# A change to a kernel

A Trainium2 kernel in Tile for eight cores. Each change is traced through the code before it is run; then its result is given, and at the end why.

## The inputs

From the reference program:

~~~python
kernel_name = 'mk_vit_tower_d1_tok_img1024_r4_361add'
~~~

The reference program's inputs, by name, type and shape, before any split over the cores:

~~~text
x: bfloat16 [16, 1, 1024, 256]
L0_tok_W1: bfloat16 [256, 128]
L0_tok_b1: bfloat16 [128]
L0_tok_W2: bfloat16 [128, 1]
L0_tok_b2: bfloat16 [1]
L0_attn_W_k: bfloat16 [256, 256]
L0_attn_W_v: bfloat16 [256, 256]
L0_attn_W_q: bfloat16 [256, 256]
L0_ffn_W1: bfloat16 [8, 1024, 256]
L0_ffn_b1: bfloat16 [8, 1024]
L0_ffn_W2: bfloat16 [8, 256, 1024]
L0_ffn_b2: bfloat16 [8, 256]
~~~

## The kernel

This version passes the check below.

~~~python
import concourse.bass as bass
import concourse.tile as tile
from concourse import mybir
from concourse.libnrt import PhysicalAddress, get_dma_mask_from_physical, logical_to_physical_core_id
from concourse.masks import make_identity
F32 = mybir.dt.float32
BF = mybir.dt.bfloat16
AF = mybir.ActivationFunctionType
OP = mybir.AluOpType
ET = mybir.EngineType
T = 16
D = 256
NH = 16
HW = 1024
def input_shard_spec():
    c = ("core_a", "core_b", "hbm")
    return {
        "x": (None, None, c, None),
        "L0_ffn_W1": (c, None, None),
        "L0_ffn_b1": (c, None),
        "L0_ffn_W2": (c, None, None),
        "L0_ffn_b2": (c, None),
    }
def kernel(tc, ins, outs):
    nc = tc.nc
    x = ins["x"]
    out = outs[0]
    PE, ACT, DVE, POOL = nc.tensor, nc.scalar, nc.vector, nc.gpsimd
    BATCHES = [(0, 2), (2, 4)] + [(u, u + 1) for u in range(4, T)]
    GROUPS = [(0, 2), (2, 4), (4, 6)] + [(u, u + 1) for u in range(6, T)]
    from contextlib import ExitStack
    with ExitStack() as es:
        es.enter_context(nc.allow_low_precision(reason="bf16 state and activations"))
        cp = es.enter_context(tc.sbuf_pool(name="const", bufs=1))
        sp = es.enter_context(tc.sbuf_pool(name="state", bufs=2))
        wp = es.enter_context(tc.sbuf_pool(name="work", bufs=2))
        xs = cp.tile([128, T, D], BF, name="xs")
        xv = x[:, 0, :, :].rearrange("t b d -> b t d")
        wn = cp.tile([128, 3, 2, D], BF, name="wn")
        w1 = cp.tile([128, 8, D], BF, name="w1")
        w2 = cp.tile([128, 2, 1024], BF, name="w2")
        b1 = cp.tile([128, 8], BF, name="b1")
        b2 = cp.tile([1, D], BF, name="b2")
        def ldx(eng, i):
            eng.dma_start(out=xs[:, 4 * i:4 * i + 4, :], in_=xv[:, 4 * i:4 * i + 4, :])
        def ldw(eng, i):
            nm = ("L0_attn_W_k", "L0_attn_W_q", "L0_attn_W_v")[i]
            eng.dma_start(out=wn[:, i], in_=ins[nm][:, :].rearrange("(c p) d -> p c d", p=128))
        ident = cp.tile([128, 128], BF, name="ident")
        nident = cp.tile([128, 128], BF, name="nident")
        eps = cp.tile([128, 1], F32, name="eps")
        sel = cp.tile([128, 128], BF, name="sel")
        mhalf = cp.tile([128, 4], F32, name="mhalf")
        scr = cp.tile([128, 1], F32, name="scr")
        wT = cp.tile([128, 2, 3 * D], BF, name="wT")
        xT = cp.tile([128, 2, T * 128], BF, name="xT")
        cdiag = cp.tile([128, 128], BF, name="cdiag")
        coff = cp.tile([128, 128], BF, name="coff")
        dg = cp.tile([128, T, 128], BF, name="dg")
        sd = cp.tile([128, T], F32, name="sd")
        wr = cp.tile([128, 2, 3 * D], BF, name="wr")
        qs = cp.tile([128, T, D], BF, name="qs")
        kn = cp.tile([128, T, D], BF, name="kn")
        mr = cp.tile([128, 2 * D], BF, name="mr")
        mg = cp.tile([128, 2 * D], BF, name="mg")
        cg = cp.tile([128, D], BF, name="cg")
        mall = cp.tile([128, 8, 2 * D], BF, name="mall")
        call = cp.tile([128, 8, D], BF, name="call")
        ybuf = cp.tile([128, T, D], BF, name="ybuf")
        recv = cp.tile([128, 7, T, D], BF, name="recv")
        hbuf = cp.tile([128, T, D], BF, name="hbuf")
        st = cp.tile([128, T, 6], F32, name="st")
        mv = cp.tile([128, T, 2], F32, name="mv")
        rs = cp.tile([128, T], F32, name="rs")
        ks = cp.tile([128, T, 32], F32, name="ks")
        st2 = cp.tile([128, T, 6], F32, name="st2")
        mv2 = cp.tile([128, T, 2], F32, name="mv2")
        ve2 = cp.tile([128, T], F32, name="ve2")
        rs2 = cp.tile([128, T], F32, name="rs2")
        w2T = cp.tile([128, 8, D], BF, name="w2T")
        kb = cp.tile([128, T, D], BF, name="kb")
        kr = cp.tile([128, T, 32], BF, name="kr")
        clo = cp.tile([1, D], BF, name="clo")
        groups = [list(range(8))]
        es.enter_context(tc.manual_schedule(engines={ET.PE, ET.Activation, ET.DVE, ET.Pool}))
        for i in range(2):
            nc.sync.dma_start(out=xs[:, 2 * i:2 * i + 2, :], in_=xv[:, 2 * i:2 * i + 2, :])
        ldw(nc.scalar, 0)
        ldx(nc.scalar, 1)
        ldw(nc.sync, 2)
        ldw(nc.sync, 1)
        ldx(nc.sync, 2)
        ldx(nc.sync, 3)
        nc.sync.dma_start(out=w2[:], in_=ins["L0_ffn_W2"][0].rearrange("(c p) o -> p c o", p=128))
        nc.sync.dma_start(out=w1[:], in_=ins["L0_ffn_W1"][0].rearrange("(c p) d -> p c d", p=128))
        nc.sync.dma_start(out=b1[:], in_=ins["L0_ffn_b1"][0].rearrange("(c p) -> p c", p=128))
        nc.sync.dma_start(out=b2[:], in_=ins["L0_ffn_b2"][:, :])
        DVE.memset(eps[:], 1e-5)
        ACT.activation(scr[:], eps[:], AF.Sqrt)
        make_identity(nc, ident[:])
        DVE.tensor_scalar(nident[:], ident[:], -1.0, None, OP.mult)
        POOL.memset(coff[:], -1.0 / D)
        DVE.tensor_tensor(cdiag[:], ident[:], coff[:], OP.add)
        POOL.memset(sel[:], 0.0)
        POOL.memset(sel[0:2, :], 1.0)
        POOL.memset(mhalf[:], -0.5)
        POOL.memset(cg[:], 0.0)
        def rstt(b):
            DVE.scalar_tensor_tensor(ks[:, 4 * b:4 * b + 4, :], sd[:, 4 * b:4 * b + 4].unsqueeze(2).broadcast_to([128, 4, 32]), 1e-6, ks[:, 4 * b:4 * b + 4, :], OP.mult, OP.add)
        def rrec(b, t0=0, t1=4):
            DVE.reciprocal(kr[:, 4 * b + t0:4 * b + t1, :].rearrange("p t n -> p (t n)"), ks[:, 4 * b + t0:4 * b + t1, :].rearrange("p t n -> p (t n)"))
        def recipk(b):
            rstt(b)
            rrec(b)
        def knmul(b):
            DVE.tensor_tensor(
                kn[:, 4 * b:4 * b + 4, :].rearrange("p t (c j n) -> p (t c) j n", c=2, j=8),
                kb[:, 4 * b:4 * b + 4, :].rearrange("p t (c j n) -> p (t c) j n", c=2, j=8),
                kr[:, 4 * b:4 * b + 4, :].rearrange("p t (c n) -> p (t c) n", c=2).unsqueeze(2).broadcast_to([128, 8, 8, NH]),
                OP.mult)
        def diag(t, eng):
            if eng is POOL:
                POOL.tensor_tensor(dg[:, t, :], nident[:], sd[:, t:t + 1].broadcast_to([128, 128]), OP.mult)
            elif eng is ACT:
                ACT.activation(dg[:, t, :], nident[:], AF.Copy, scale=sd[:, t:t + 1])
            else:
                DVE.tensor_scalar(dg[:, t, :], nident[:], sd[:, t:t + 1], None, OP.mult)
        p1 = es.enter_context(tc.psum_pool(name="p1", bufs=1))
        def bank(name):
            return p1.tile([128, 512], F32, name=name)
        rot = {"a": 0, "b": 0}
        ROT = {"a": ("A0", "A1", "z"), "b": ("sqp", "qp", "pt", "dps0")}
        def rbank(r):
            rot[r] += 1
            return bank(ROT[r][(rot[r] - 1) % len(ROT[r])])
        def bfv(t):
            return t[:].bitcast(BF)
        if True:
            POOLSQ = (0, 1, 3, 5)
            ACTSQ = (2, 7)
            pks = {}
            sqs = {}
            wps = {}
            def wtr(m):
                wps[m] = bfv(rbank("a"))[:, 0:512].rearrange("p (a c b) -> p a c b", a=2, c=2)
                for kc in range(2):
                    for c in range(2):
                        PE.transpose(wps[m][:, kc, c, :], wn[:, m, c, kc * 128:(kc + 1) * 128], ident[:])
            def wcp(m, kc, eng):
                o_ = wr[:, kc, m * D:(m + 1) * D].rearrange("p (c j n) -> p c j n", c=2, j=8)
                i_ = wps[m][:, kc].rearrange("p c (n j) -> p c j n", j=8)
                (ACT.copy if eng is ACT else DVE.tensor_copy)(o_, i_)
            def wcen(m):
                p = rbank("b")[:].rearrange("p (a c) -> p a c", a=2)
                for kc in range(2):
                    for k2 in range(2):
                        PE.matmul(p[:, kc, :], (cdiag if k2 == kc else coff)[:], wr[:, k2, m * D:(m + 1) * D], start=k2 == 0, stop=k2 == 1)
                wps[m] = p
            def wfin(m):
                ACT.copy(wT[:, :, m * D:(m + 1) * D], wps[m])
            def m_trans0(nm, u):
                p = bfv(bank(nm)).rearrange("p (u c h i) -> p u c h i", u=2, c=2, h=2)
                for v in range(2):
                    for c in range(2):
                        for hc in range(2):
                            PE.transpose(p[:, v, c, hc, :], w2[:, hc, (2 * (u + v) + c) * 128:(2 * (u + v) + c + 1) * 128], ident[:])
                wps[10 + u] = p
            def m_tcopy(u, eng=None):
                v = u % 2
                (DVE.tensor_copy if eng is DVE else ACT.copy)(w2T[:, 2 * u:2 * u + 2, :].rearrange("p c (h o) -> p c h o", h=2), wps[10 + u - v][:, v])
            def stats(u):
                for t in (2 * u, 2 * u + 1):
                    DVE.bn_stats(st[:, t, :], xs[:, t, :])
            def aggr(u):
                for t in (2 * u, 2 * u + 1):
                    DVE.bn_aggr(mv[:, t, :], st[:, t, :])
            def stdv(b):
                ACT.activation(sd[:, 4 * b:4 * b + 4], mv[:, 4 * b:4 * b + 4, 1], AF.Sqrt, bias=eps[:, 0:1])
            pts0 = {}
            def xtr(u):
                pts0[u] = bfv(rbank("a"))[:, 0:512].rearrange("p (a c b) -> p a c b", a=2, c=2)
                for i in range(2):
                    for kc in range(2):
                        PE.transpose(pts0[u][:, i, kc, :], xs[:, 2 * u + i, kc * 128:(kc + 1) * 128], ident[:])
            def xcp(u, eng):
                o_ = xT[:, :, 2 * u * 128:(2 * u + 2) * 128].rearrange("p k (i b) -> p i k b", i=2)
                (ACT.copy if eng is ACT else DVE.tensor_copy)(o_, pts0[u])
            def kproj(u):
                pk = rbank("b")[:].rearrange("p (a c) -> p a c", a=2)
                for i in range(2):
                    t = 2 * u + i
                    for kc in range(2):
                        PE.matmul(pk[:, i, :], xT[:, kc, t * 128:(t + 1) * 128], wT[:, kc, 0:D], start=kc == 0, stop=kc == 1)
                pks[u] = pk
            def kcopy(u):
                ACT.copy(kb[:, 2 * u:2 * u + 2, :], pks[u])
                sqs[u] = hbuf[:, 2 * u:2 * u + 2, :]
                kv = kb[:, 2 * u:2 * u + 2, :]
                if u in ACTSQ:
                    ACT.activation(sqs[u], pks[u], AF.Square)
                else:
                    if u in POOLSQ:
                        POOL.tensor_tensor(sqs[u], kv, kv, OP.mult)
            def dsq(u):
                kv = kb[:, 2 * u:2 * u + 2, :]
                DVE.tensor_tensor(sqs[u], kv, kv, OP.mult)
            kps = {}
            def kred(b):
                kp = rbank("a")[:, 0:128]
                for i in range(2):
                    sv = sqs[2 * b + i].rearrange("p t (c j n) -> p j t c n", c=2, j=8)
                    for j in range(8):
                        PE.matmul(kp[:, i * 64:(i + 1) * 64].rearrange("p (t c n) -> p t c n", t=2, c=2), ident[:], sv[:, j], start=j == 0 and i == 0, stop=j == 7, skip_group_check=True)
                kps[b] = kp
            def ksqrt(b):
                ACT.activation(ks[:, 4 * b:4 * b + 4, :].rearrange("p t n -> p (t n)"), kps[b], AF.Sqrt)
            warm = bank("dps1")
            def fill2(n):
                w = bank("A0")
                for i in range(n):
                    PE.matmul(w[:, 0:128], ident[:], nident[:], start=True, stop=True, skip_group_check=True)
            def fill(n):
                for i in range(n):
                    PE.matmul(warm[:, 0:128], ident[:], nident[:], start=True, stop=True, skip_group_check=True)
            fill(14)
            xtr(0)
            stats(0)
            xcp(0, DVE)
            wtr(0)
            wcp(0, 0, ACT)
            wcp(0, 1, DVE)
            xtr(1)
            fill(2)
            xcp(1, DVE)
            wcen(0)
            wfin(0)
            aggr(0)
            xtr(2)
            xcp(2, DVE)
            wtr(2)
            wcp(2, 0, ACT)
            wcp(2, 1, ACT)
            kproj(0)
            kcopy(0)
            stats(1)
            for u in range(1, 8):
                if u == 4:
                    aggr(2)
                    aggr(3)
                if u == 5:
                    aggr(4)
                    aggr(5)
                if u + 2 < 8:
                    xtr(u + 2)
                    xcp(u + 2, DVE)
                if u == 2:
                    wtr(1)
                    aggr(1)
                if u == 3:
                    wcen(2)
                    wcp(1, 0, ACT)
                    wcp(1, 1, ACT)
                    stdv(0)
                kproj(u)
                kcopy(u)
                if u == 3:
                    wfin(2)
                    kred(0)
                if u == 4:
                    ksqrt(0)
                    wcen(1)
                    stats(5)
                if u == 5:
                    wfin(1)
                    recipk(0)
                if u <= 3:
                    stats(u + 1)
                if u == 4:
                    for t in (1, 2, 3):
                        diag(t, POOL)
                if u == 6:
                    DVE.reciprocal(rs[:, 0:4], sd[:, 0:4])
                    dsq(4)
                    kred(1)
                    dsq(6)
            knmul(0)
            stdv(1)
            stdv(2)
            ksqrt(1)
            kred(2)
            ksqrt(2)
            kred(3)
            ksqrt(3)
            for t in range(4, 8):
                diag(t, POOL)
        S = [None, None]
        Q = {}
        dps = {}
        def bj(ap):
            return ap.rearrange("p (j n) -> p j n", j=8).unsqueeze(2).broadcast_to([128, 8, 8, NH])
        def v4(ap):
            return ap.rearrange("p (j i n) -> p j i n", j=8, i=8)
        def vproj(t):
            for h in range(2):
                d = bank(f"dps{h}")[:, 0:128]
                for kc in range(2):
                    PE.matmul(d, xT[:, kc, t * 128:(t + 1) * 128], wT[:, kc, 2 * D + h * 128:2 * D + (h + 1) * 128], start=kc == 0, stop=(kc == 1 and t == 0), skip_group_check=True)
                dps[t, h] = d
        qp = {}
        def qproj(u):
            p = bank("qp")[:].rearrange("p (a c) -> p a c", a=2)
            for i in range(2):
                t = 2 * u + i
                for kc in range(2):
                    PE.matmul(p[:, i, :], xT[:, kc, t * 128:(t + 1) * 128], wT[:, kc, D:2 * D], start=kc == 0, stop=kc == 1)
            qp[u] = p
        def qcopy(u):
            for i in range(2):
                t = 2 * u + i
                if u == 0:
                    DVE.tensor_scalar(qs[:, t, :], qp[u][:, i, :], rs[:, t:t + 1], None, OP.mult)
                else:
                    ACT.activation(qs[:, t, :], qp[u][:, i, :], AF.Copy, scale=rs[:, t:t + 1])
        sqp = {}
        sls = {}
        def qred(t, h):
            if h == 0:
                sqp[t] = bank("qp" if t == T - 1 else "sqp")[:, 0:D]
            for j in range(8):
                PE.matmul(sqp[t][:, h * 128:(h + 1) * 128], ident[:], Q[t, h][:, j * 128:(j + 1) * 128], start=(h == 0 and j == 0), stop=j == 7, skip_group_check=True)
        def sqv(t):
            return sqp[t].rearrange("p (c i n) -> p c i n", c=2, i=8)
        def silu_a(t):
            sl = wp.tile([128, D], BF, name="sl")
            ACT.activation(sl[:].rearrange("p (c n i) -> p c i n", c=2, i=8), sqv(t), AF.Silu)
            sls[t] = [sl]
        def silu_b(t):
            sc = wp.tile([128, D], BF, name="sc")
            ACT.copy(sc[:].rearrange("p (c n i) -> p c i n", c=2, i=8), sqv(t))
            sls[t].append(sc)
        def silu(t):
            silu_a(t)
            silu_b(t)
        os_ = {}
        def post_o(t):
            os_[t] = wp.tile([128, D], BF, name="o")
            DVE.tensor_tensor(os_[t][:], sls[t][0][:], sls[t][1][:], OP.mult)
        def post_h(t):
            DVE.tensor_tensor(hbuf[:, t, :], os_[t][:], xs[:, t, :], OP.add)
        def post_s(t):
            DVE.bn_stats(st2[:, t, :], hbuf[:, t, :])
        def post_a(t):
            DVE.bn_aggr(mv2[:, t, :], st2[:, t, :])
        def group_of(t):
            for (a, b) in GROUPS:
                if a <= t < b:
                    return a, b
        def post_v(t):
            a, b = group_of(t)
            if t == b - 1:
                DVE.tensor_scalar(ve2[:, a:b], mv2[:, a:b, 1], 1e-5, None, OP.add)
                power(a, b)
        def power(a, b):
            POOL.tensor_tensor(rs2[:, a:b], ve2[:, a:b], mhalf[:, 0:b - a], OP.pow)
        def power4(b):
            POOL.tensor_tensor(rs[:, 4 * b:4 * b + 4], sd[:, 4 * b:4 * b + 4], mhalf[:], OP.pow)
        hns = {}
        pts = {}
        hTs = {}
        zs = {}
        def hnorm(t, eng):
            hn = wp.tile([128, 128], BF, name="hn", bufs=4)
            if eng is DVE:
                DVE.tensor_scalar(hn[:], ident[:], rs2[:, t:t + 1], None, OP.mult)
            else:
                ACT.activation(hn[:], ident[:], AF.Copy, scale=rs2[:, t:t + 1])
            hns[t] = hn
        def htrans(us, nm="pt"):
            pt = bank(nm)[:].rearrange("p (a k b) -> p a k b", a=2, k=2)
            for i, u in enumerate(us):
                for kc in range(2):
                    PE.matmul(pt[:, i, kc, :], hbuf[:, u, kc * 128:(kc + 1) * 128], hns[u][:], start=(i == 0 and kc == 0), stop=True, skip_group_check=True)
            pts[us[0]] = pt
        def hcopy(us, eng=None):
            n = len(us)
            hT = wp.tile([128, 2, 2, 128], BF, name="hT")
            (DVE.tensor_copy if eng is DVE else ACT.copy)(hT[:, 0:n], pts[us[0]][:, 0:n])
            for i, u in enumerate(us):
                hTs[u] = hT[:, i]
        def zmm(us, nm="z"):
            zb = bank(nm)
            for i, u in enumerate(us):
                g = u // 2
                z = zb[:, i * D:(i + 1) * D]
                PE.matmul(z, ident[:], hbuf[:, u, :], start=True, stop=False)
                PE.matmul(z, sel[:], call[:, g, :], start=False, stop=False)
                for kc in range(2):
                    PE.matmul(z, hTs[u][:, kc, :], mall[:, g, kc * D:(kc + 1) * D], start=False, stop=kc == 1)
            zs[us[0]] = zb
        def ycopy(us, eng=None):
            n = len(us)
            (DVE.tensor_copy if eng is DVE else ACT.copy)(ybuf[:, us[0]:us[0] + n, :].rearrange("p t d -> p (t d)"), zs[us[0]][:, 0:n * D])
        P = {}
        U = {}
        dd = {}
        A = {}
        def mulP(t, h):
            P[h] = wp.tile([128, HW], BF, name=f"P{h}", bufs=1)
            for c in range(2):
                r = slice(c * 512, (c + 1) * 512)
                k = kn[:, t, h * 128 + c * 64:h * 128 + (c + 1) * 64].rearrange("p (j n) -> p j n", j=4).unsqueeze(2).broadcast_to([128, 4, 8, NH])
                DVE.tensor_tensor(P[h][:, r].rearrange("p (j i n) -> p j i n", j=4, i=8), S[h][:, r].rearrange("p (j i n) -> p j i n", j=4, i=8), k, OP.mult)
        def red(t, h):
            for j in range(8):
                PE.matmul(dps[t, h], dg[:, t, :], P[h][:, j * 128:(j + 1) * 128], start=False, stop=j == 7, skip_group_check=True)
        def delta(t, h):
            dd[h] = wp.tile([128, 128], BF, name=f"d{h}")
            if t == 0:
                DVE.tensor_scalar(dd[h][:], dps[t, h], rs[:, t:t + 1], None, OP.mult)
            else:
                ACT.activation(dd[h][:], dps[t, h], AF.Copy, scale=rs[:, t:t + 1])
        def mulU(t, h):
            U[h] = wp.tile([128, HW], BF, name=f"U{h}")
            DVE.tensor_tensor(
                v4(U[h][:]), dd[h][:].rearrange("p (i n) -> p i n", i=8).unsqueeze(1).broadcast_to([128, 8, 8, NH]),
                bj(kn[:, t, h * 128:(h + 1) * 128]), OP.mult)
        def addS():
            for c in range(2):
                A[0, c] = bank(f"A{c}")
                PE.matmul(A[0, c][:], ident[:], S[0][:, c * 512:(c + 1) * 512], start=True, stop=False)
        def addU():
            for c in range(2):
                PE.matmul(A[0, c][:], ident[:], U[0][:, c * 512:(c + 1) * 512], start=False, stop=True)
        def addV():
            A[1] = wp.tile([128, HW], BF, name="A1")
            DVE.tensor_tensor(A[1][:], S[1][:], U[1][:], OP.add)
        def tanh(t, h):
            Sn = sp.tile([128, HW], BF, name=f"S{h}", bufs=3)
            if t == 0:
                ACT.activation(Sn[:], U[h][:], AF.Tanh)
            elif h == 0:
                for c in range(2):
                    ACT.activation(Sn[:, c * 512:(c + 1) * 512], A[0, c][:], AF.Tanh)
            else:
                for c in range(2):
                    ACT.activation(Sn[:, c * 512:(c + 1) * 512], A[1][:, c * 512:(c + 1) * 512], AF.Tanh)
            S[h] = Ss[t, h] = Sn
        Ss = {}
        def mulQ(t, h, eng):
            Q[t, h] = wp.tile([128, HW], BF, name=f"Q{h}", bufs=3)
            eng.tensor_tensor(v4(Q[t, h][:]), v4(Ss[t, h][:]), bj(qs[:, t, h * 128:(h + 1) * 128]), OP.mult)
        mp = {}
        def m_mm(hc, c0, c1):
            if hc not in mp:
                mp.setdefault("m", bank("z") if "m" not in mp else mp["m"])
                mp[hc] = mp["m"][:, hc * D:(hc + 1) * D]
            for c in range(c0, c1):
                PE.matmul(mp[hc], w1[:, c, hc * 128:(hc + 1) * 128], w2T[:, c, :], start=(c == 0 and hc == 0), stop=c == 7, skip_group_check=True)
        def m_copy():
            ACT.copy(mr[:], mp["m"][:])
        def m_cen():
            mp["c"] = bank("z")
            for kc in range(2):
                for k2 in range(2):
                    PE.matmul(mp["c"][:, kc * D:(kc + 1) * D], (cdiag if k2 == kc else coff)[:], mr[:, k2 * D:(k2 + 1) * D], start=k2 == 0, stop=k2 == 1)
        def m_fin():
            ACT.copy(mg[:], mp["c"][:])
        def m_bias():
            mp["b"] = bank("pt")[0:1, 0:D]
            for c in range(8):
                PE.matmul(mp["b"], b1[:, c:c + 1], w2T[:, c, :], start=c == 0, stop=False)
            PE.matmul(mp["b"], ident[0:1, 0:1], b2[:], start=False, stop=True)
        def m_bhi():
            ACT.copy(cg[0:1, :], mp["b"])
        def m_blo():
            DVE.tensor_tensor(clo[:], mp["b"], cg[0:1, :], OP.subtract)
            nc.sync.dma_start(out=cg[1:2, :], in_=clo[:])
        with tc.collective(replica_groups=groups, shared_outs=[mall[:], call[:], recv[:]], sems=2 + len(BATCHES)) as cc:
            def m_send(i):
                dst, src = ((mall, mg), (call, cg))[i]
                cc.remote_dma_broadcast_einops(dst[:], src[:], remote_sem=cc.sems[i], repeat="R p f -> S p R f")
                cc.wait_inc(cc.sems[i], 16, acquire=[dst[:]])
            def send(bi):
                t0, t1 = BATCHES[bi]
                sem = cc.sems[2 + bi]
                for arm in tc.SwitchCoreId([ET.Pool, ET.SP], n=256):
                    rank = arm.logical % 8
                    node = arm.node_id_4
                    base = arm.logical - rank
                    phys = [logical_to_physical_core_id(base + r, node) for r in range(8)]
                    if rank != 0:
                        dst = PhysicalAddress.from_phys(phys[0])
                        cc.remote_dma(
                            recv[:, rank - 1, t0:t1, :], ybuf[:, t0:t1, :], remote_sem=sem,
                            pid=dst.pnc, routing_id=dst.rid,
                            dma_engine_mask=get_dma_mask_from_physical(phys[rank], phys[0]))
                    else:
                        ov = out[t0:t1].rearrange("t b d -> b t d")
                        nc.sync.dma_start(out=ov[0:128], in_=ybuf[:, t0:t1, :])
                        inc = sum(bin(get_dma_mask_from_physical(phys[r], phys[0])).count("1") for r in range(1, 8))
                        cc.wait_inc(sem, inc, acquire=[recv[:, :, t0:t1, :]])
                        for t in range(t0, t1):
                            nc.sync.dma_start(out=out[t, 128:].rearrange("(r p) d -> p r d", p=128), in_=recv[:, :, t, :])
            done = [0]
            QDVE = (0, 9, 13)
            def do_y(us, eng=None):
                ycopy(us, eng)
                for u in us:
                    if u == BATCHES[done[0]][1] - 1:
                        send(done[0])
                        done[0] += 1
            def hstep(u):
                return u + 5 if u <= 4 else u + 4
            def m_all(f, *a):
                return lambda: f(*a)
            EARLY_ACT = {
                1: [m_all(m_tcopy, 3)],
                2: [m_all(m_copy)],
                3: [m_all(m_fin)],
                4: [m_all(m_bhi)],
            }
            EARLY_PE = {
                0: [m_all(m_mm, 0, 0, 4), m_all(m_mm, 1, 0, 4)],
                1: [m_all(m_mm, 0, 4, 8), m_all(m_mm, 1, 4, 8)],
                2: [m_all(m_cen)],
                3: [m_all(m_bias)],
            }
            def stat1(t):
                DVE.bn_stats(st[:, t, :], xs[:, t, :])
            def stat_end():
                for u in (6, 7):
                    aggr(u)
                DVE.tensor_scalar(sd[:, 12:16], mv[:, 12:16, 1], 1e-5, None, OP.add)
            def sd3():
                DVE.tensor_tensor(sd[:, 12:16], sd[:, 12:16], rs[:, 12:16], OP.mult)
            EXTRA = {
                1: [m_all(recipk, 1)],
                2: [m_all(knmul, 1)],
                3: [m_all(rstt, 2), m_all(rrec, 2, 0, 2)],
                4: [m_all(rrec, 2, 2, 4)],
                5: [m_all(stat1, 12), m_all(stat1, 13)],
                6: [m_all(knmul, 2)],
                7: [m_all(stat1, 14), m_all(stat1, 15), m_all(stat_end)],
                8: [m_all(sd3)],
                9: [m_all(rstt, 3), m_all(rrec, 3, 0, 2)],
                10: [m_all(rrec, 3, 2, 4)],
                11: [m_all(knmul, 3)],
            }
            ADIAG = {3: 8, 4: 9, 5: 10, 6: 11, 9: 12, 10: 13, 11: 14, 12: 15}
            vproj(0)
            qproj(0)
            m_trans0("pt", 2)
            m_trans0("z", 0)
            for t in range(T):
                last = t == T - 1
                hns_t, hcs_t, zs_t = [[u for u in range(T) if hstep(u) == t - d] for d in (0, 1, 2)]
                if t > 0:
                    mulP(t, 0)
                    red(t, 0)
                if hcs_t:
                    htrans(hcs_t)
                if t > 0:
                    mulP(t, 1)
                    red(t, 1)
                if zs_t:
                    zmm(zs_t)
                if last:
                    mulQ(14, 1, POOL)
                if t >= 2:
                    silu_a(t - 2)
                if t == 0:
                    ACT.activation(scr[:], eps[:], AF.Silu)
                delta(t, 0)
                if t >= 2:
                    silu_b(t - 2)
                if hcs_t:
                    hcopy(hcs_t)
                delta(t, 1)
                for f in EXTRA.get(t, ()):
                    f()
                if t >= 3:
                    post_s(t - 3)
                mulU(t, 0)
                if t >= 3:
                    post_a(t - 3)
                if t >= 2:
                    post_o(t - 2)
                mulU(t, 1)
                if t >= 2:
                    post_h(t - 2)
                if t >= 3:
                    post_v(t - 3)
                if t > 0:
                    addU()
                    addV()
                if t - 1 in QDVE:
                    mulQ(t - 1, 1, DVE)
                if last:
                    post_s(13)
                if t == 0:
                    m_tcopy(0, DVE)
                    m_tcopy(1, DVE)
                    qcopy(0)
                    DVE.reciprocal(rs[:, 4:12], sd[:, 4:12])
                for f in EARLY_ACT.get(t, ()):
                    f()
                if t == 4:
                    m_blo()
                tanh(t, 0)
                if zs_t:
                    do_y(zs_t)
                for u in hns_t:
                    hnorm(u, ACT)
                if t in ADIAG:
                    diag(ADIAG[t], ACT)
                if t % 2 == 1 and not last:
                    qcopy((t + 1) // 2)
                tanh(t, 1)
                if t == 0:
                    m_tcopy(2)
                if t in (3, 5):
                    m_send({3: 0, 5: 1}[t])
                if not last:
                    mulQ(t, 0, POOL)
                    if t not in QDVE and t != 14:
                        mulQ(t, 1, POOL)
                if t == 7:
                    power4(3)
                if last:
                    zmm(hcs_t)
                if t + 1 < T:
                    vproj(t + 1)
                if t % 2 == 0 and t < 14:
                    qproj((t + 2) // 2)
                if 1 <= t and not last:
                    qred(t - 1, 0)
                    qred(t - 1, 1)
                for f in EARLY_PE.get(t, ()):
                    f()
                if not last:
                    addS()
            qred(14, 0)
            htrans([11])
            post_a(13)
            post_v(13)
            do_y([10])
            mulQ(15, 0, DVE)
            hcopy([11])
            qred(14, 1)
            zmm([11], "A0")
            silu(14)
            mulQ(15, 1, DVE)
            hnorm(12, DVE)
            qred(15, 0)
            htrans([12], "A1")
            hcopy([12])
            do_y([11])
            qred(15, 1)
            hnorm(13, DVE)
            post_o(14)
            post_h(14)
            zmm([12], "pt")
            silu(15)
            htrans([13], "dps0")
            post_s(14)
            post_o(15)
            post_a(14)
            hcopy([13])
            post_h(15)
            post_v(14)
            zmm([13], "z")
            do_y([12])
            post_s(15)
            do_y([13])
            post_a(15)
            hnorm(14, DVE)
            post_v(15)
            htrans([14], "dps1")
            hcopy([14])
            zmm([14], "sqp")
            do_y([14])
            hnorm(15, DVE)
            htrans([15], "A0")
            hcopy([15])
            zmm([15], "A1")
            do_y([15])
~~~

## The check

Each version is built for the chip and then run in the instruction-level simulator with its race detector on. The run must end, and the outputs must be finite and agree with the reference within bounds. A version can fail by a data race, a semaphore race, a deadlock, NaN or inf, wrong values, a read of memory that it has not written, or a refusal by the build. The simulator fills memory that was never written with NaN and refuses most reads of bytes that still belong to an earlier tile. Tile gives a tile its slot at its first write; tiles of one tag take their slots in the order in which the code first writes them, while other ready work may be reordered; a deadlock over slots is found when the kernel is built.

## Change 1, to the kernel above

~~~diff
--- before.py
+++ after.py
@@ -446,9 +446,12 @@
                     ACT.activation(Sn[:, c * 512:(c + 1) * 512], A[1][:, c * 512:(c + 1) * 512], AF.Tanh)
             S[h] = Ss[t, h] = Sn
         Ss = {}
-        def mulQ(t, h, eng):
-            Q[t, h] = wp.tile([128, HW], BF, name=f"Q{h}", bufs=3)
-            eng.tensor_tensor(v4(Q[t, h][:]), v4(Ss[t, h][:]), bj(qs[:, t, h * 128:(h + 1) * 128]), OP.mult)
+        def mulQ(t, h, eng, j0=0, j1=8):
+            if (t, h) not in Q:
+                Q[t, h] = wp.tile([128, HW], BF, name=f"Q{h}", bufs=3)
+            k = qs[:, t, h * 128 + j0 * 16:h * 128 + j1 * 16].rearrange("p (j n) -> p j n", n=NH).unsqueeze(2).broadcast_to([128, j1 - j0, 8, NH])
+            r = slice(j0 * 128, j1 * 128)
+            eng.tensor_tensor(Q[t, h][:, r].rearrange("p (j i n) -> p j i n", i=8, n=NH), Ss[t, h][:, r].rearrange("p (j i n) -> p j i n", i=8, n=NH), k, OP.mult)
         mp = {}
         def m_mm(hc, c0, c1):
             if hc not in mp:
@@ -502,7 +505,8 @@
                         for t in range(t0, t1):
                             nc.sync.dma_start(out=out[t, 128:].rearrange("(r p) d -> p r d", p=128), in_=recv[:, :, t, :])
             done = [0]
-            QDVE = (0, 9, 13)
+            QDVE = (0,)
+            QSPL = range(6, 14)
             def do_y(us, eng=None):
                 ycopy(us, eng)
                 for u in us:
@@ -541,8 +545,7 @@
                 5: [m_all(stat1, 12), m_all(stat1, 13)],
                 6: [m_all(knmul, 2)],
                 7: [m_all(stat1, 14), m_all(stat1, 15), m_all(stat_end)],
-                8: [m_all(sd3)],
-                9: [m_all(rstt, 3), m_all(rrec, 3, 0, 2)],
+                9: [m_all(sd3), m_all(rstt, 3), m_all(rrec, 3, 0, 2)],
                 10: [m_all(rrec, 3, 2, 4)],
                 11: [m_all(knmul, 3)],
             }
@@ -557,39 +560,46 @@
                 if t > 0:
                     mulP(t, 0)
                     red(t, 0)
+                if t >= 3:
+                    post_s(t - 3)
                 if hcs_t:
                     htrans(hcs_t)
+                if zs_t:
+                    zmm(zs_t)
+                if t % 2 == 0 and 2 <= t < 14:
+                    qproj((t + 2) // 2)
                 if t > 0:
                     mulP(t, 1)
                     red(t, 1)
-                if zs_t:
-                    zmm(zs_t)
+                    addS()
                 if last:
                     mulQ(14, 1, POOL)
-                if t >= 2:
-                    silu_a(t - 2)
                 if t == 0:
                     ACT.activation(scr[:], eps[:], AF.Silu)
                 delta(t, 0)
                 if t >= 2:
-                    silu_b(t - 2)
+                    silu(t - 2)
                 if hcs_t:
                     hcopy(hcs_t)
                 delta(t, 1)
+                if zs_t:
+                    do_y(zs_t)
+                for u in hns_t:
+                    hnorm(u, ACT)
+                if t - 1 in QSPL:
+                    mulQ(t - 1, 1, DVE, 6, 8)
                 for f in EXTRA.get(t, ()):
                     f()
-                if t >= 3:
-                    post_s(t - 3)
                 mulU(t, 0)
                 if t >= 3:
                     post_a(t - 3)
                 if t >= 2:
                     post_o(t - 2)
+                if t >= 3:
+                    post_v(t - 3)
                 mulU(t, 1)
                 if t >= 2:
                     post_h(t - 2)
-                if t >= 3:
-                    post_v(t - 3)
                 if t > 0:
                     addU()
                     addV()
@@ -606,15 +616,11 @@
                     f()
                 if t == 4:
                     m_blo()
-                tanh(t, 0)
-                if zs_t:
-                    do_y(zs_t)
-                for u in hns_t:
-                    hnorm(u, ACT)
                 if t in ADIAG:
                     diag(ADIAG[t], ACT)
-                if t % 2 == 1 and not last:
-                    qcopy((t + 1) // 2)
+                if t > 0 and t % 2 == 0 and not last:
+                    qcopy(t // 2)
+                tanh(t, 0)
                 tanh(t, 1)
                 if t == 0:
                     m_tcopy(2)
@@ -622,7 +628,9 @@
                     m_send({3: 0, 5: 1}[t])
                 if not last:
                     mulQ(t, 0, POOL)
-                    if t not in QDVE and t != 14:
+                    if t in QSPL:
+                        mulQ(t, 1, POOL, 0, 6)
+                    elif t not in QDVE and t != 14:
                         mulQ(t, 1, POOL)
                 if t == 7:
                     power4(3)
@@ -630,15 +638,13 @@
                     zmm(hcs_t)
                 if t + 1 < T:
                     vproj(t + 1)
-                if t % 2 == 0 and t < 14:
-                    qproj((t + 2) // 2)
+                if t == 0:
+                    qproj(1)
                 if 1 <= t and not last:
                     qred(t - 1, 0)
                     qred(t - 1, 1)
                 for f in EARLY_PE.get(t, ()):
                     f()
-                if not last:
-                    addS()
             qred(14, 0)
             htrans([11])
             post_a(13)
~~~

### Trace

**Step 1. Inventory in diff order.**
- `mulQ` gains `j0, j1`, reuses an existing `Q[t, h]` tile, and slices `Ss`, `Q` and `qs` by j. It touches tags Q0 and Q1 (bufs=3).
- `QDVE` becomes `(0,)`; `QSPL = range(6, 14)` is new.
- `sd3` moves from `EXTRA[8]` to the head of `EXTRA[9]` (sd, rs columns 12:16).
- `post_s(t - 3)` moves up, ahead of `mulP(t, 1)` (hbuf, st2).
- `zmm(zs_t)` moves ahead of `mulP(t, 1)`/`red(t, 1)` (bank z).
- `qproj((t + 2) // 2)` moves from the end of an even trip to before `red(t, 1)` for 2 <= t < 14; `qproj(1)` stays at the end of trip 0 (bank qp).
- `addS()` moves from the end of trip t-1 to after `red(t, 1)` (banks A0, A1).
- The two silu halves become one call between the deltas (sqp, sl, sc).
- `do_y` and `hnorm` move to after `delta(t, 1)` (bank z, ybuf, hn).
- The DVE part of `mulQ(t - 1, 1, DVE, 6, 8)` is added before `EXTRA`, the POOL part `0, 6` at the end of the trip.
- `post_v` moves ahead of `mulU(t, 1)` (ve2, rs2).
- `qcopy((t + 1) // 2)` at odd t becomes `qcopy(t // 2)` at even t > 0 (bank qp, qs); `tanh(t, 0)` follows it.

**Step 2. Split `mulQ`.** Does the pair cover the tile? For t=6, h=1, POOL writes columns 0:768 from `qs[:, 6, 128:224]` (96 = 6×16). At trip 7, DVE writes 768:1024 from `qs[:, 6, 224:256]` (32 = 2×16). The views are [128,6,8,16] and [128,2,8,16], matching the broadcast k. All operands are bf16 in SBUF, legal for both engines. Both parts precede `qred(t - 1, 1)` in trip t. The last split is t=13, with its DVE part in trip 14 and its `qred(13, 1)` later in trip 14. Trip 14 itself keeps `mulQ(14, 1, POOL)` under `if last`. No column stays unwritten.

**Step 3. Lifetime of S and Q in the split.** Does the late DVE read of `Ss[t - 1, 1]` lose its slot? S1 has three slots; in trip t the newest tile is S from t-1 until `tanh(t, 1)`, which takes another slot. The read comes earlier in the code and is tracked. Closed by `bufs=3`.

**Step 4. `sd3`.** Reader order: `power4(3)` on POOL in trip 7 writes `rs[:, 12:16]`; `stat_end` in trip 7 wrote `sd[:, 12:16]`. Trip 9 runs `sd3`, then `rstt(3)`, and `diag(12, ACT)` comes later in trip 9. Every reader of the product follows it in code.

**Step 5. `post_s`, `post_v`, `hnorm`.** `post_s(t - 3)` needs hbuf t-3, written by `post_h` in trip t-1. `hnorm(u)` has u = t-4 for u >= 5; its `post_v(t - 4)` ran in trip t-1. Group (4, 6): trip 9 normalises 4 and 5, and `post_v(5)` ran in trip 8. Group (2, 4): trip 7 normalises 2, and `post_v(3)` ran in trip 6. Each rs2 value precedes its reader.

**Step 6. `addS` and `addU`.** In trip t, S[0] is still the tile from `tanh(t - 1, 0)`, so the value is unchanged. The new A0 and A1 tiles wait for the tanh reads of trip t-1, which precede in code. Trip 15 still gets an `addS`, since the guard is `t > 0`; its `addU` follows. Sound.

**Step 7. Bank z and sqp.** The first `zmm` is in trip 7 (hstep(0) = 5), long after `m_fin` of trip 3. Each later `zmm` follows the previous trip's `do_y`. In trip 15 the second `zmm(hcs_t)` for u=10 follows `do_y([9])` in code, whose ACT work needs only deltas and reds already ahead of it on PE. `silu(t - 2)` reads sqp[t-2] before `qred(t - 1, 0)` rewrites it. No reversal there.

**Step 8. Bank qp, the early trips.** Does any `qproj` overtake the copy of the earlier tile? `p1` has `bufs=1`, so tag qp has one slot. `qproj(0)` is before the loop, `qcopy(0)` runs on DVE in trip 0, then `qproj(1)` at the end of trip 0. That is in order. Trip 1 is odd: no `qproj`, and now no `qcopy` either (formerly `qcopy(1)` stood there). Trip 2: `if t % 2 == 0 and 2 <= t < 14: qproj((t + 2) // 2)` gives `qproj(2)`, placed before `red(2, 1)`. `qcopy(t // 2)` = `qcopy(1)` stands far below, after the deltas. So the first write of qp tile 2 precedes in code the only read of qp tile 1.

**Step 9. What the wait leads to.** Tile gives `qproj(2)` its slot only once tile 1 is released, and the release depends on all accessors, `qcopy(1)` among them. That read is `ACT.activation(qs[:, t, :], qp[u][:, i, :], AF.Copy, ...)` on ACT. Ahead of it on ACT in trip 2 stands `delta(2, 1)`, which reads `dps[2, 1]` finished by `red(2, 1)`. On PE, `red(2, 1)` stands after `qproj(2)`. The cycle is: `qproj(2)` → `qcopy(1)` → `delta(2, 1)` (ACT order) → `red(2, 1)` → `qproj(2)` (PE order).

**Step 10. Can reordering break the cycle?** By data alone `qcopy(1)` needs only `qproj(1)` and rs, so free reordering could run it early. But `tc.manual_schedule(engines={ET.PE, ET.Activation, ET.DVE, ET.Pool})` names both PE and ACT, and its plain meaning is that their streams keep code order. The skill's account of TensorE (page on matmul and the clock gate) gives no hardware escape: only LDWEIGHTS is pulled ahead, and MATMULs stay in program order; ACT is strict FIFO. A middle trip repeats it: t=8 issues `qproj(5)` before `qcopy(4)`. At t=14 `qproj` is skipped, so only `qcopy(7)` runs.

**Step 11. Weighing.** The split `mulQ`, the moved statistics, z, sqp and `addS` hold. The qp slot is requested in trip 2 while its previous tile is still unread, and the read is queued behind work that needs PE to pass that request. This happens on every schedule that respects the manual order, and would be met when slots are assigned at build. The forecast is a deadlock; the remaining doubt is whether the scheduler could move `qcopy(1)` forward.

Verdict before the run: it deadlocks (chance of passing: 5 in 100).

### Result

The version deadlocked.

~~~text
concourse.bass_interp.DeadlockException: Deadlock detected!
Tile qp_612 (needed by I-613, InstMatmult from kernel.py::315) is waiting for a slot of tag 'qp' (without tag= or offset=, a tile's tag is its name) of pool 'p1' (bufs=1); all of that tag's slots are held by qp_503.
If the tiles on a line above must be live at the same time, raise bufs= for their tag or give some of them another tag.
Core 0, ins I-614, InstMatmult from kernel.py::315 deadlocked waiting for instruction I-613, InstMatmult from kernel.py::315 to start in instruction I-614
Core 0, ins I-615, InstMatmult from kernel.py::315 deadlocked waiting for instruction I-614, InstMatmult from kernel.py::315 to start in instruction I-615
Core 0, ins I-620, InstMatmult from kernel.py::415 deadlocked waiting for instruction I-616, InstMatmult from kernel.py::315 to start in instruction I-620
Core 0, ins I-621, InstMatmult from kernel.py::415 deadlocked waiting for instruction I-620, InstMatmult from kernel.py::415 to start in instruction I-621
Core 0, ins I-622, InstMatmult from kernel.py::415 deadlocked waiting for instruction I-621, InstMatmult from kernel.py::415 to start in instruction I-622
Core 0, ins I-625, InstMatmult from kernel.py::415 deadlocked waiting for instruction I-624, InstMatmult from kernels/tile_own_1
~~~

## Trying a fix

Steps 8 to 10 found it: `qp_612`, wanted by I-613, is tile 2 of `qproj(2)`; `qp_503`, tile 1, holds the slot until `qcopy(1)`. The cut list's I-620 is likely `red(2, 1)`. One repair is to issue each later `qproj` after the previous `qcopy`; odd trips keep both moves.

~~~diff
--- before.py
+++ after.py
@@ -567,6 +567,6 @@
                 if zs_t:
                     zmm(zs_t)
-                if t % 2 == 0 and 2 <= t < 14:
-                    qproj((t + 2) // 2)
+                if t % 2 == 1 and 3 <= t < 14:
+                    qproj((t + 1) // 2)
                 if t > 0:
                     mulP(t, 1)
~~~

Trips 3, 5, to 13 now issue `qproj(2)` to `qproj(7)`. Each follows the previous trip's `qcopy` and precedes its own copy in the next trip, ahead of the `mulQ` calls that read it. `qproj(1)` stays in trip 0, so the count is still eight. No bank or buffer is added. The remaining risk is a second fault hidden by the deadlock, in the moved `zmm`, `do_y` or split `mulQ`; their orders recount cleanly. Chance of passing: 89 in 100.

The patched version passed the check.

The run confirms that the check passes with `qproj` at odd trips; this was not run on a chip. The patch cures the fault for the check. "odd trips keep both moves" is false: `qproj(2)` stood at the end of trip 2 and now comes in trip 3, so its earlier issue is given up. `qcopy((t + 1) // 2)` at odd t, untested here, would keep it.

## Why change 1 failed

The deciding rule is Tile's: with `bufs=1` a tag's only slot stays held until all accessors of its tile finish, and under `manual_schedule` PE and ACT keep code order. The message states the slot wait and the PE chain; the code gives the ACT half. Before the change, `qcopy(1)` ran in trip 1 and `qproj(2)` came at the end of trip 2, so no request for the slot preceded the last read.

On a chip. The build stops while the instructions are being ordered, so no program exists and nothing reaches a chip.

The trace in hindsight. The forecast was right. Steps 8 and 9 decided it: their cycle contains the slot wait and the PE chain that the message prints.

Step 2 is false at "Trip 14 itself keeps `mulQ(14, 1, POOL)` under `if last`": `last` is t = 15, so that call is issued in trip 15.

Step 8 is false at "the only read of qp tile 1": `qcopy(1)` loops `i` over 2 and issues two ACTIVATEs. Step 7 is false at "needs only deltas and reds": the copy in `do_y([9])` reads what `zmm([9])` wrote, and `silu(13)` and `hcopy([10])`, ahead of it on ACT, read `qred` and `htrans` results; all of these also stand earlier on PE, so its closure holds. Step 6 is false for trip 1 at "wait for the tanh reads of trip t-1": `tanh(0, 0)` reads `U[0]`, so the first `addS` waits for the readers of the A0 and A1 tiles made before the loop, which also precede it in code. None of the four changes the cycle.

Step 10 rested on the "plain meaning" of `manual_schedule`; the result settles that doubt, since the scheduler did not bring `qcopy(1)` forward. The build stopped at the request in trip 2, so its t=8 repetition was not reached. The pass of the patched version agrees with the closures of the other hunks, which it keeps, but tests none of them alone.

To carry over. When a producer and its consumer move to new places under a manual schedule, check for each tag, in PSUM or SBUF, the tile whose slot the next tile must take (with one slot, the tile just before it). Where `manual_schedule` names the engines concerned, none of its accessors may stand after the next tile's first write on the writing engine, or itself need, or be queued behind work that needs, an instruction standing after that write.
